# A change to a kernel

A Trainium2 kernel in raw Bass. Each change is traced through the code before it is run; then its result is given, and at the end why.

## The inputs

From the reference program:

~~~python
kernel_name = 'mk_gnn_resnorm_d4_gnn_r64_5759e9'
~~~

The reference program's inputs, by name, type and shape:

~~~text
x: float32 [100000, 32]
src: int32 [25000]
dst: int32 [25000]
edge_attr3_2x32: float32 [25000, 2, 32]
edge_attr_3: float32 [25000, 3]
edge_attr_32: float32 [25000, 32]
edge_weight: float32 [25000]
L0_gnn_w1: float32 [1, 64]
L0_gnn_b1: float32 [64]
L0_gnn_w2: float32 [64, 384]
L0_gnn_b2: float32 [384]
L2_gnn_W1: float32 [96, 64]
L2_gnn_b1: float32 [64]
L2_gnn_W2: float32 [64, 32]
L2_gnn_b2: float32 [32]
L3_gnn_W1: float32 [32, 32]
L3_gnn_b1: float32 [32]
L3_gnn_W2s: float32 [32, 64]
L3_gnn_b2s: float32 [64]
L3_gnn_W2d: float32 [32, 64]
L3_gnn_b2d: float32 [64]
L3_gnn_attn: float32 [1, 2, 32]
~~~

## The kernel

This version passes the check below. Parts that the changes do not touch are left out, as marked.

~~~python
from contextlib import ExitStack
from functools import partial
from math import pi, sqrt
import concourse.bass as bass
from concourse import mybir
N_NODES, FEAT = 100000, 32
N_EDGES = 25000
P = 128
T = -(-N_EDGES // P)
E_PAD = P * T
FULL = N_EDGES // T
EVEN = FULL // 16 * 16
# ... lines 13 to 15 left out
HI = -(-(N_NODES >> LOG_LO) // 16) * 16
# ... lines 17 to 26 left out
ENDS = 8
# ... lines 28 to 33 left out
SLOTS = 2
# ... lines 35 to 43 left out
EARLY = CHUNKS - 1
# ... lines 45 to 50 left out
D_ROWS = 60
D_CHUNKS = N_NODES // (P * D_ROWS)
D_TAIL = N_NODES - D_CHUNKS * P * D_ROWS
TAIL_P, TAIL_ROWS = D_TAIL // 4, 4
NODE_STEPS = 3
N_WEIGHT_LOADS = 20
UNIT_ROWS = 12
D_UNITS = D_ROWS // UNIT_ROWS
PLAIN = 2
X_SLOTS, XP_SLOTS = 2, 3
DST_FIRST = 1
COPIES_FIRST = (4, 2)
PAIRS_PER_COPY = 2
EW_SLOTS = 3
QUADS_AHEAD = 8
# ... lines 66 to 71 stand in the diff
    ALU, ACT, AX = mybir.AluOpType, mybir.ActivationFunctionType, mybir.AxisListType.X
    with ExitStack() as ctx:
        def sb(name, shape, dt=f32):
            return ctx.enter_context(nc.sbuf_tensor(name, shape, dt))
        def sem(name):
            return ctx.enter_context(nc.semaphore(name))
        def dram(name, shape, dt=f32):
            return nc.dram_tensor(name, shape, dt).ap()
        pos_table = dram("pos_table", (HI * P, 1))
# ... lines 81 to 90 left out
        def edge_rows(words, width):
            return words[:, 0:T * width].rearrange("p (t f) -> p t f", f=width)
# ... lines 93 to 101 left out
        def carver(of):
            at = [0]
            def carve(parts, *dims, dt=f32):
# ... lines 105 to 108 left out
                view = of[0:parts, at[0]:at[0] + words]
# ... lines 110 to 161 left out
        end_col = sb("end_col", [P, 32])
# ... lines 163 to 168 left out
        gw2 = sb("gw2", [HF + 1, 2 * HF])
        gtmp = sb("gtmp", [HF + 1, HF])
        attn_rep = sb("attn_rep", [P, HF])
        gw1 = sb("gw1", [P, P])
        gw3 = sb("gw3", [HF + 1, FEAT])
        gb1 = sb("gb1", [P, FEAT])
        gb1c = sb("gb1c", [P, FEAT])
        nodes_w = sb("nodes_w", [P, 2 * P])
        nodes_t = sb("nodes_t", [P, P])
# ... lines 178 to 183 stand in the diff
        src_rows = [sem(f"src_rows_{c}") for c in range(CHUNKS)]
        dst_rows = [sem(f"dst_rows_{c}") for c in range(CHUNKS)]
        pos_rows = sem("pos_rows")
        x_loaded, x_stored = [sem(f"x_loaded_{k}") for k in range(X_SLOTS)], [sem(f"x_stored_{k}") for k in range(XP_SLOTS)]
        node_pos_in, x_copied = sem("node_pos_in"), sem("x_copied")
        var_ready, std_ready = sem("var_ready"), sem("std_ready")
        centered, squared = sem("centered"), sem("squared")
        ends_ready, ends_turned = sem("ends_ready"), sem("ends_turned")
        carry_ready, carry_turned = sem("carry_ready"), sem("carry_turned")
# ... lines 193 to 203 left out
        msg_cleared = sem("msg_cleared")
        zeros_stored, count_ready, count_turned = sem("zeros_stored"), sem("count_ready"), sem("count_turned")
        short_ready = sem("short_ready")
        few_done, more_done, rest_done = sem("few_done"), sem("more_done"), sem("rest_done")
        hop_done, hop_more, hop_rest = sem("hop_done"), sem("hop_more"), sem("hop_rest")
        first_hop_ready, first_hop_out = sem("first_hop_ready"), sem("first_hop_out")
        sums2_in = [sem(f"sums2_in_{c}") for c in range(CHUNKS)]
        short_in = sem("short_in")
        acc_ready = sem("acc_ready")
# ... lines 213 to 219 stand in the diff
        e_cat, e_turned, e_catT = sem("e_cat"), sem("e_turned"), sem("e_catT")
        e_h, e_hT, e_v, e_vused = sem("e_h"), sem("e_hT"), sem("e_v"), sem("e_vused")
        a_cat, a_turned, a_catT, a_mm = sem("a_cat"), sem("a_turned"), sem("a_catT"), sem("a_mm")
        a_act, a_used = sem("a_act"), sem("a_used")
        quad_rows = [[sem(f"quad_rows_{k}_{s}") for s in range(SLOTS)] for k in (3, 4)]
        rf_in = [sem(f"rf_in_{s}") for s in range(SLOTS)]
        exp_req, exp_done = sem("exp_req"), sem("exp_done")
        res_mm, res_used = sem("res_mm"), sem("res_used")
# ... lines 228 to 251 left out
        x_in = cv(P, X_SLOTS, D_ROWS, FEAT)
        cv = carver(A_sum[:].rearrange("p t f -> p (t f)"))
        x_out = cv(P, XP_SLOTS, D_ROWS, FEAT + 1)
        cv = carver(work_flat)
        n_x = cv(P, SLOTS, D_ROWS, FEAT)
        n_o = cv(P, SLOTS, D_ROWS, FEAT)
        n_q = cv(P, SLOTS, D_ROWS, FEAT)
        n_s = cv(P, SLOTS * 4, D_ROWS)
        n_xT = small2[:].rearrange("p a t -> p (a t)")[:, 0:SLOTS * 3 * P].rearrange("p (s w) -> p s w", s=SLOTS)
        cv = carver(A_sum[:].rearrange("p t f -> p (t f)"))
        keys, top, top_i = cv(P, 3, T), cv(P, 3, TOP), cv(P, 3, TOP, dt=i32)
        kept, run, before, run_end, spare = cv(P, T), cv(P, T), cv(P, T), cv(P, T), cv(P, TOP)
# ... lines 264 to 271 left out
        unit = cv(P, T, 5)
# ... lines 273 to 308 left out
        def bcast(ap, n):
            return ap.unsqueeze(len(ap.shape)).to_broadcast(list(ap.shape) + [n])
# ... lines 311 to 314 left out
        def pipeline(eng, *steps, after={}, loop=False, head=0):
            lag = len(steps) - 1
            def turn(i, parity):
                for k, step in enumerate(steps):
                    if step is None or isinstance(i, int) and not 0 <= i - k < QUADS:
                        continue
                    step(i - k, (parity - k) % SLOTS)
            i = 0
            while i < QUADS + lag:
                end = min([t for t in after if t >= i] + [QUADS - 1]) + 1
                pairs = (end - i) // 2
                if loop and i > lag + head and i % 2 == 0 and pairs > 1:
                    with eng.Fori(i // 2, i // 2 + pairs) as pair:
                        turn(pair * 2, 0)
                        turn(pair * 2 + 1, 1)
                    i += 2 * pairs
                else:
                    turn(i, i % 2)
# ... lines 333 to 339 left out
        def quad_of(turn):
            if isinstance(turn, int) and turn < END_QUADS:
                return QUADS - END_QUADS + turn
            return turn - END_QUADS
# ... lines 344 to 349 left out
        HOOKS = dict(soft_max=12, exp_scores=13, weights=13, exp_rows=14, normalise=15, turn=16, take_turned=17, product=18,
                     take_product=19, sums=20, add=21, square=22, variance=23, root=24, scale=25)
        def in_time(hooks):
            after, late = {}, []
            last = QUADS + SLOTS - 1
            timed = [(CHUNK_QUADS * c + HOOKS[name], partial(part, c)) for name, part, chunks in hooks for c in chunks]
# ... lines 356 to 361 left out
        def in_turn(*steps):
            for i in range(CHUNKS + len(steps) - 1):
                for k, step in enumerate(steps):
# ... lines 365 to 371 left out
        NODE_PAIRS = [(0, 3, False), (3, 4, False), (4, 5, False), (5, D_CHUNKS // 2, True)]
        assert D_CHUNKS % 2 == 1 and D_UNITS % 2 == 1
        def node_chunks(eng, body, first, last, tail):
            if first == 0:
                body(0, 0, 0, P, D_ROWS)
                body(1, 0, 1, P, D_ROWS)
                first = 1
            if last > first:
                with eng.Fori(first, last) as i:
                    body(i * 2, i, 0, P, D_ROWS)
                    body(i * 2 + 1, i, 1, P, D_ROWS)
            if tail:
                body(D_CHUNKS - 1, D_CHUNKS // 2, 0, P, D_ROWS)
                body(D_CHUNKS, D_CHUNKS // 2, 1, TAIL_P, TAIL_ROWS)
        def node_rows(ap, c, parts):
            if parts == P:
                return ap[bass.ds(c * (P * D_ROWS), P * D_ROWS), :].rearrange("(p r) f -> p r f", p=P)
            return ap[D_CHUNKS * P * D_ROWS:N_NODES, :].rearrange("(p r) f -> p r f", p=parts)
        def node_units(slot, n_rows):
            if n_rows == TAIL_ROWS:
                return [(0, slot, TAIL_ROWS)]
            return [(j, (slot + j) % SLOTS, UNIT_ROWS) for j in range(D_UNITS)]
        block = ctx.enter_context(nc.Block())
        @block.sync
        def _(sp):
# ... lines 397 to 434 left out
            def x_parts(c):
                return (P, D_ROWS) if c < D_CHUNKS else (TAIL_P, TAIL_ROWS)
            def load_x(c):
                parts, n_rows = x_parts(c)
                if c >= X_SLOTS:
                    sp.wait_ge(x_copied, c - X_SLOTS + 1)
                sp.dma_start(x_in[0:parts, c % X_SLOTS, 0:n_rows, :], node_rows(x, c, parts)).then_inc(x_loaded[c % X_SLOTS], 16)
            def store_x(c):
                parts, n_rows = x_parts(c)
                sp.wait_ge(x_copied, c + 1)
                sp.dma_start(node_rows(x_pos, c, parts), x_out[0:parts, c % XP_SLOTS, 0:n_rows, :]
# ... lines 446 to 455 left out
            full_rows = D_CHUNKS * P * D_ROWS
            sp.dma_start(node_pos[:, 0:D_CHUNKS * D_ROWS].rearrange("p (c r) -> p c r", r=D_ROWS),
                         pos_table[0:full_rows, :].rearrange("(c p r) a -> p c (r a)", p=P, r=D_ROWS)).then_inc(node_pos_in, 16)
            sp.dma_start(node_pos[0:TAIL_P, D_CHUNKS * D_ROWS:D_CHUNKS * D_ROWS + TAIL_ROWS],
                         pos_table[full_rows:N_NODES, :].rearrange("(p r) a -> p (r a)", r=TAIL_ROWS)).then_inc(node_pos_in, 16)
            for c in range(D_CHUNKS + 1):
                store_x(c)
                if c + X_SLOTS <= D_CHUNKS:
                    load_x(c + X_SLOTS)
            def exchange(k, of, order=range(CHUNKS)):
                for i, c in enumerate(order):
                    sp.wait_ge(table_ready, parts_until(k) - CHUNKS + i + 1)
                    sp.dma_start(chunk(tables[k].rearrange(main3, t=T), c), chunk(of, c)).then_inc(table_stored, 16)
            def load_nodes(c, half, slot, parts, n_rows):
                sp.wait_ge(n_turned, c * D_UNITS + D_UNITS)
                sp.dma_start(n_x[0:parts, slot, 0:n_rows, :], node_rows(x, c, parts)).then_inc(n_loaded[slot], 16)
# ... lines 472 to 474 left out
            node_chunks(sp, load_nodes, 0, 1, False)
            exchange(0, tmp_wide)
            ahead = [1] + [last + 1 for _, last, _ in NODE_PAIRS[:2]] + [D_CHUNKS // 2]
            node_chunks(sp, load_nodes, ahead[0], ahead[1], False)
# ... lines 479 to 484 left out
            node_chunks(sp, load_nodes, ahead[1], ahead[2], False)
# ... lines 486 to 490 left out
            node_chunks(sp, load_nodes, ahead[2], ahead[3], True)
# ... lines 492 to 527 left out
        def _(pool):
# ... lines 529 to 594 left out
            for k in range(XP_SLOTS):
                pool.wait_ge(x_stored[k], 16 * len(range(k, D_CHUNKS + 1, XP_SLOTS)))
# ... lines 597 to 660 left out
            for k in (3, 4):
                pool.wait_ge(table_stored, 16 * parts_until(k))
                pool.wait_ge(gather_ok, k + 2)
                for q in range(QUADS):
# ... lines 665 to 673 left out
                    first = 4 * (quad_of(q) if k == 3 else q)
                    gather(lambda t: A_src[:, t, :], tables[k], pos_i, edge_limit, lambda t: here,
                           range(first, first + 4))
            for slot in range(SLOTS):
                pool.wait_ge(n_stored[slot], 16 * (D_CHUNKS // 2 + 1))
            for i, c in enumerate(LAST_ORDER):
# ... lines 680 to 686 left out
        def _(act):
# ... lines 688 to 693 left out
            def norm_steps(of, squares=A_sum, order=range(CHUNKS), scale=1.0 / FEAT, bias=eps_t):
                base = done["norm"] * CHUNKS
                done["norm"] += 1
                def square(i):
                    act.wait_ge(f_centered, base + i + 1)
                    nc.scalar.activation(chunk(squares, order[i]), chunk(of, order[i]), ACT.Square).then_inc(f_squared, 1)
# ... lines 700 to 706 left out
            def next_square(of):
                done["square"] += 1
                act.wait_ge(centered, done["square"])
                nc.scalar.activation(A_sum[:], of[:], ACT.Square).then_inc(squared, 1)
# ... lines 711 to 722 left out
            def copy_x(c):
                parts, n_rows = (P, D_ROWS) if c < D_CHUNKS else (TAIL_P, TAIL_ROWS)
                to = x_out[0:parts, c % XP_SLOTS, 0:n_rows, :]
# ... lines 726 to 731 left out
                nc.scalar.copy(to[:, :, FEAT], node_pos[0:parts, c * D_ROWS:c * D_ROWS + n_rows])
                nc.scalar.copy(to[:, :, 0:FEAT], x_in[0:parts, c % X_SLOTS, 0:n_rows, :]).then_inc(x_copied, 1)
            act.wait_ge(ew_turned, 1)
            nc.scalar.copy(ew_rows[:, 0, :], banks[0][:, 0:P])
            nc.scalar.copy(ew_rows[0:T - P, 1, :], banks[1][0:T - P, 0:P]).then_inc(ew_copied, 1)
# ... lines 737 to 746 left out
            copies = list(range(D_CHUNKS + 1))
# ... lines 748 to 760 left out
                nc.scalar.activation(hidT[:, u % PAIRS_DEEP, :], ew_all[:, q % EW_SLOTS, slot * 2 * P:(slot + 1) * 2 * P], ACT.Relu,
                                     bias=b1col[:], scale=w1col[:]).then_inc(hid_ready, 1)
                if slot == 1 and q + EW_SLOTS < QUADS:
                    act.wait_ge(hid_ready, u + 1 + PAIRS_DEEP)
                    load_ew(q + EW_SLOTS)
                if copies and u % PAIRS_PER_COPY == 1:
                    copy_x(copies.pop(0))
            norm(A_dst, ONE_VAR / FEAT, one_eps)
            act.wait_ge(gather_ok, 2)
# ... lines 770 to 776 stand in the diff
                slot, parts, u = unit_sizes(c, j)
                width = (nr // 4) * parts
# ... lines 779 to 794 stand in the diff
                var, dev = n_s[0:parts, 4 * slot, 0:n_rows], n_s[0:parts, 4 * slot + 1, 0:n_rows]
                def node_root(k, scale, eps):
                    act.wait_ge(n_var, c * 2 + k)
                    nc.scalar.activation(dev, var, ACT.Sqrt, scale=scale, bias=eps[0:parts]).then_inc(n_std, 1)
                def node_square(half):
                    rows = slice(half * (n_rows // 2), (half + 1) * (n_rows // 2))
                    act.wait_ge(n_z, 2 * c + half + 1)
                    nc.scalar.activation(n_q[0:parts, slot, rows, :], n_o[0:parts, slot, rows, :],
                                         ACT.Square).then_inc(n_zsq, 1)
                def node_store():
                    node_root(2, 1.0 / FEAT, eps_t)
                    act.wait_ge(n_out, c + 1)
                    act.dma_start(node_rows(out, c, parts), n_o[0:parts, slot, 0:n_rows, :]).then_inc(n_stored[slot], 16)
                return [lambda: node_root(1, THREE_VAR / FEAT, three_eps), lambda: node_square(0), lambda: node_square(1),
                        node_store]
            def nodes(first, last_pair, tail):
                chunks = list(range(2 * first, 2 * last_pair)) + ([D_CHUNKS - 1, D_CHUNKS] if tail else [])
# ... lines 812 to 826 stand in the diff
            next_root(1.0)
            for window in NODE_PAIRS[1:]:
                nodes(*window)
            next_square(A_src)
            next_root(TWO_VAR / FEAT, two_eps)
            next_root(THREE_VAR / FEAT, three_eps)
            norm(A_dst)
            for slot in range(SLOTS):
                act.wait_ge(n_stored[slot], 16 * (D_CHUNKS // 2 + 1))
            act.sem_inc(e_catT, SLOTS)
            act.sem_inc(e_hT, SLOTS)
            def copy_turned(q, slot):
                act.wait_ge(e_turned, q + (1 + SLOTS))
                act.wait_ge(e_h, q + 1)
                nc.scalar.copy(catT[:, slot, :], banks[slot][0:96, :]).then_inc(e_catT, 1)
# ... lines 842 to 863 left out
            def copy_turned3(q, slot):
                act.wait_ge(a_turned, q + (1 + SLOTS))
                act.wait_ge(a_mm, q + 1)
                nc.scalar.copy(catT3[:, slot, :], banks[slot][0:HF + 1, :]).then_inc(a_catT, 1)
            def slope(q, slot):
# ... lines 869 to 873 left out
                nc.scalar.copy(A_dst[:, bass.ds(q * 4, 4), :], banks[4 + slot][:, 0:P].rearrange("p (t f) -> p t f", f=FEAT)
# ... lines 875 to 890 left out
            def take_turned(width, n):
                act.wait_ge(msg_turned, n)
                if width > 512:
                    nc.scalar.copy(msgT[:, 512:width], banks[7][:, 0:width - 512])
                width = min(width, 512)
                nc.scalar.copy(msgT[:, 0:width], banks[6][:, 0:width]).then_inc(msg_T, 1)
            def take_product(columns, n):
                act.wait_ge(msg_mm, n)
                to = A_msg[:, columns, :].rearrange("p t f -> p (t f)")
                width = min(to.shape[1], 512)
                if to.shape[1] > 512:
                    nc.scalar.copy(to[:, 512:], banks[7][:, 0:to.shape[1] - 512])
                nc.scalar.copy(to[:, 0:width], banks[6][:, 0:width]).then_inc(msg_out, 1)
            def take_sums(c):
# ... lines 905 to 911 left out
                nc.scalar.copy(run_same[:, :, 1:], mid(same[:, columns_of(c)], FEAT))
                nc.scalar.copy(sums_rows[:, 16:], banks[7][:, 0:MSG - 512].rearrange("p (t f) -> p t f", f=FEAT))
                nc.scalar.copy(sums_rows[:, 0:16], banks[6][:].rearrange("p (t f) -> p t f", f=FEAT)).then_inc(msg_out, 1)
            def columns_of(c):
                return slice(c * GATHER_CHUNK, (c + 1) * GATHER_CHUNK)
            first, early = slice(0, ENDS), range(EARLY)
# ... lines 918 to 936 left out
            with act.Else():
# ... lines 938 to 951 left out
                take_product(first, EARLY + 2)
# ... lines 953 to 958 left out
        def _(pe):
            def turn(out_ap, in_ap, n):
                return nc.tensor.transpose(out_ap, in_ap, ident[0:n, 0:n])
            seams = {"n": 0}
            def seam(width):
                seams["n"] += 1
                pe.wait_ge(ends_ready, 3 + seams["n"])
                turn(banks[6][0:width, 0:P], end_col[:, 0:width], P).then_inc(ends_turned, 1)
                pe.wait_ge(carry_ready, seams["n"])
                turn(banks[7][:, 0:width], seam_shift[0:width, :], width).then_inc(carry_turned, 1)
            pe.wait_ge(consts_ready, 1)
            half = HI // 2
            pe.wait_ge(digits_ready, 1)
            for h in range(2):
                nc.tensor.matmul(banks[6 + h][:, 0:half], zero_hot[:], iota16[:, 0:half], start=True, stop=False)
            pe.sem_inc(onehots_used, HIST_SLOTS)
            for i in range(T // GATHER_CHUNK):
                for k in range(HIST_UNITS):
# ... lines 977 to 979 left out
                    for j in range(2):
                        for h in range(2):
                            last = nc.tensor.matmul(banks[6 + h][:, 0:half], lo_hot[:, 2 * slot + j, :],
                                                    hi_hot[:, 2 * slot + j, h * half:(h + 1) * half],
                                                    start=False, stop=False)
                    last.then_inc(onehots_used, 1)
            for h in range(2):
                last = nc.tensor.matmul(banks[6 + h][:, 0:half], zero_hot[:], iota16[:, 0:half], start=False, stop=True)
            last.then_inc(counted, 1)
            pe.wait_ge(loaded_edges, 96)
            turn(banks[0][:, 0:P], ew[:, 0:P], P)
            turn(banks[1][0:T - P, 0:P], ew[:, P:T], P).then_inc(ew_turned, 1)
            pe.wait_ge(count_copied, 1)
            for h in range(2):
                of = node_count[:, h * half:(h + 1) * half]
                nc.tensor.matmul(banks[2 + h][:, 0:half], upto, of, start=True, stop=True)
                last = nc.tensor.matmul(banks[4 + h][:, 0:half], all_ones, of, start=True, stop=True)
            last.then_inc(summed, 1)
            pe.wait_ge(pos_f_ready, 1)
            for k in range(7):
                n = min(P, HI - k * P)
                last = turn(banks[4 + k // 4][0:n, (k % 4) * P:(k % 4 + 1) * P], pos_f[:, k * P:k * P + n], P)
# ... lines 1002 to 1006 left out
            turn(banks[6][0:1, 0:P], end_col[:, 0:1], P).then_inc(ends_turned, 1)
# ... lines 1008 to 1021 left out
                                                w2fold[:], start=True, stop=True)
                    last.then_inc(radial_ready, 1)
            for i in range(SHORT_AFTER * GATHER_CHUNK // 4):
                radial_pair(i)
            pe.wait_ge(count_ready, 1)
            turn(banks[6][0:1, P:2 * P], most_edges[:], P)
            turn(banks[6][0:1, 0:P], spare[:, 0:1], P).then_inc(count_turned, 1)
            for i in range(SHORT_AFTER * GATHER_CHUNK // 4, QUADS):
                radial_pair(i)
# ... lines 1031 to 1061 stand in the diff
                    pe.wait_ge(count_ready, 2)
                    turn(banks[6][0:1, 0:P], end_col[:, 0:1], P).then_inc(count_turned, 1)
            seam(32)
            pe.sem_inc(e_turned, SLOTS)
            pe.sem_inc(e_h, SLOTS)
            pe.sem_inc(e_v, SLOTS)
            def turn_cat(q, slot):
                pe.wait_ge(e_cat, q + 1)
                pe.wait_ge(e_catT, q + 1)
                for j in range(4):
                    last = turn(banks[slot][0:96, j * P:(j + 1) * P], cat[:, slot, j, :], P)
# ... lines 1073 to 1091 left out
            def turn_cat3(q, slot):
                pe.wait_ge(a_cat, q + 1)
                pe.wait_ge(a_catT, q + 1)
                for j in range(4):
                    last = turn(banks[slot][0:HF + 1, j * P:(j + 1) * P], cat3[:, slot, j, :], P)
# ... lines 1097 to 1110 left out
            def turn_messages(first_column, n_quads, n):
# ... lines 1112 to 1114 left out
                for k in range(n_quads):
                    t = first_column + 4 * k
                    last = turn(banks[6 + k // 4][:, k % 4 * P:(k % 4 + 1) * P],
# ... lines 1118 to 1126 left out
            after, late = in_time([("turn", lambda c: turn_messages(c * GATHER_CHUNK, CHUNK_QUADS, c + 1), early),
# ... lines 1128 to 1143 left out
        def _(v):
            ends_reg = []
            count = {"norm": 0, "seq": 0, "root": 0, "square": 0, "ends": 0, "turned": 0, "carry": 0}
            def step(ins):
                count["seq"] += 1
                ins.then_inc(dve_seq, 1)
                v.wait_ge(dve_seq, count["seq"])
# ... lines 1151 to 1161 left out
            def total(o, a, op=ALU.add):
                return v.tensor_reduce(out=o, in_=a, axis=AX, op=op)
# ... lines 1164 to 1168 left out
            def norm_steps(a, make, finish, squares=A_sum, order=range(CHUNKS), centered=False):
                base = count["norm"] * CHUNKS
                count["norm"] += 1
                def center(i):
# ... lines 1173 to 1177 left out
                    step(total(chunk(stat, c), chunk(a, c)))
                    step(ts(chunk(stat, c), chunk(stat, c), -1.0 / FEAT, ALU.mult))
                    tt(chunk(a, c), chunk(a, c), bcast(chunk(stat, c), FEAT), ALU.add).then_inc(f_centered, 1)
                def variance(i):
                    c = order[i]
                    v.wait_ge(f_squared, base + i + 1)
                    total(chunk(stat, c), chunk(squares, c)).then_inc(f_var, 1)
# ... lines 1185 to 1192 left out
            def seam(to, width, state_row, carry_row, mask, op0, op1, first, back=False, columns=None):
                e = 0 if back else to.shape[1] - 1
                count["ends"] += 1
                done(v.tensor_copy(end_col[:, 0:width], to[:, e, :]), ends_ready, count["ends"])
                v.wait_ge(ends_turned, count["ends"])
                w = slice(0, width)
                flip = slice(None, None, -1) if back else slice(None)
                step(v.tensor_tensor_scan(out=seam_state[w, flip], data0=rows[w, state_row, flip],
                                          data1=banks[6][w, 0:P][:, flip], initial=first, op0=op0, op1=op1))
                edge = P - 1 if back else 0
                step(v.memset(seam_shift[w, edge:edge + 1], first))
# ... lines 1204 to 1211 left out
                def add_carry(at):
                    for f in range(width):
                        last = stt(to[:, at, f], mask[:, at], carry[:, f:f + 1], to[:, at, f], op0, op1)
                    step(last)
                def add_carry_few(at):
                    by_mask = carried[:, :, w]
                    step(tt(by_mask, bcast(mask[:, at], width), mid(carry[:, w], ENDS), op0))
# ... lines 1219 to 1229 left out
            def scan(to, of, mask, op0, op1, first, back=False):
                flip = slice(None, None, -1) if back else slice(None)
                for f in range(of.shape[2]):
                    last = v.tensor_tensor_scan(out=to[:, flip, f], data0=mask[:, 0:of.shape[1]][:, flip], data1=of[:, flip, f],
                                                initial=first, op0=op0, op1=op1)
# ... lines 1235 to 1274 left out
            for h, at in enumerate(halves):
# ... lines 1276 to 1279 left out
            for h, at in enumerate(halves):
# ... lines 1281 to 1301 left out
            for k, e in enumerate((T - 1, 0)):
# ... lines 1303 to 1314 left out
            total(end_col[:, 2:3], in_first[:])
            step(total(end_col[:, 3:4], in_final[:]))
            count["ends"] += 1
            done(tt(end_col[:, 0:1], end_col[:, 2:3], end_col[:, 3:4], ALU.max), ends_ready, count["ends"])
            v.wait_ge(ends_turned, count["ends"])
            step(total(end_col[0:1, 1:2], banks[6][0:1, 0:P], ALU.max))
            step(v.tensor_copy(n_ends[:], end_col[0:1, 1:2]))
# ... lines 1322 to 1330 left out
            step(total(most_edges[:], std[:], ALU.max))
            v.wait_ge(loaded_edges, 96)
            step(tt(rel_sq, rel_t, rel_t, ALU.mult))
            root(total(stat[:], rel_sq))
            for to, of in ((0, 1), (1, 2), (2, 0), (3, 1), (4, 2)):
                ins = tt(unit[:, :, to], rel_t[:, :, of], std[:], ALU.mult)
# ... lines 1337 to 1366 left out
            for w, n in ((gw1, P), (gw3, HF + 1)):
                step(total(end_col[0:n, 0:1], w[0:n, :]))
                step(ts(end_col[0:n, 0:1], end_col[0:n, 0:1], -1.0 / FEAT, ALU.mult))
                if w is gw3:
                    step(ts(gw3[:], gw3[:], end_col[0:n, 0:1], ALU.add))
                else:
                    for k in range(4):
                        q = slice(32 * k, 32 * k + 32)
                        ins = ts(gw1[q, q], gw1[q, q], end_col[q, 0:1], ALU.add)
                    step(ins)
            step(total(end_col[:, 0:1], gb1[:]))
            step(ts(end_col[:, 0:1], end_col[:, 0:1], -1.0 / FEAT, ALU.mult))
            step(ts(gb1c[:], gb1[:], end_col[:, 0:1], ALU.add))
# ... lines 1380 to 1383 left out
            def make_short():
# ... lines 1385 to 1417 left out
                done(total(spare[:, 0:1], kept), count_ready, 1)
                v.wait_ge(count_turned, 1)
                step(total(spare[0:1, 8:10], banks[6][0:1, 0:2 * P].rearrange("p (a b) -> p a b", a=2), ALU.max))
# ... lines 1421 to 1469 left out
            for c in range(CHUNKS):
# ... lines 1471 to 1473 left out
                n3 = unit[:, cols, 0:3].unsqueeze(2).to_broadcast([P, GATHER_CHUNK, 8, 3])
                a4 = vec_a.rearrange("p t (v i) -> p t v i", i=3)
                def n_rows(k):
                    return bcast(unit[:, cols, k:k + 3], 8)
# ... lines 1478 to 1485 left out
                step(total(ff[:, :, 8:16], a4))
                step(tt(crossed, n_rows(1), f_rows(2), ALU.mult))
                step(tt(a4r, n_rows(2), f_rows(1), ALU.mult))
                step(tt(crossed, crossed, a4r, ALU.subtract))
                for i in range(GATHER_CHUNK // 4):
                    for slot in range(SLOTS):
# ... lines 1492 to 1496 left out
                        at, two = bass.ds(t_in, 2), all_banks[:, first_bank:first_bank + 2, :]
# ... lines 1498 to 1508 left out
                    for slot in range(SLOTS):
                        v.wait_ge(radial_used, i * 2 + (c * GATHER_CHUNK // 2 + slot + 1 + PAIRS_DEEP))
                        at, mine = bass.ds(i * 4 + 2 * slot, 2), prod[:, 2 * slot:2 * slot + 2, :]
                        total(path_sums[:, at, :], mine.rearrange("p j (a b) -> p j a b", b=16)).then_inc(prod_used, 1)
                v.wait_ge(prod_used, (c + 1) * GATHER_CHUNK // 2 + SLOTS)
                n_first = unit[:, cols, 0:3].unsqueeze(2).to_broadcast([P, GATHER_CHUNK, 8, 3])
# ... lines 1515 to 1536 left out
            def nodes(c, half, slot, parts, n_rows):
                n_unit = len(node_units(slot, n_rows))
                def s(k):
                    return n_s[0:parts, 4 * slot + k, 0:n_rows]
                o, q = n_o[0:parts, slot, 0:n_rows, :], n_q[0:parts, slot, 0:n_rows, :]
                var, dev, r = s(0), s(1), s(2)
                def nroot(k, ins):
                    done(ins, n_var, c * 2 + k)
                    v.wait_ge(n_std, c * 2 + k)
                    nstep(v.reciprocal(r, dev))
                n_in = [0]
                def nstep(ins):
                    n_in[0] += 1
# ... lines 1550 to 1556 stand in the diff
                    tt(o[:, rows, :], o[:, rows, :], mid(gb1c[0:parts], n_rows // 2), ALU.add).then_inc(n_z, 1)
                v.wait_ge(n_zsq, 2 * c + 1)
                total(var[:, halves[0]], q[:, halves[0], :])
                v.wait_ge(n_zsq, 2 * c + 2)
                nroot(2, total(var[:, halves[1]], q[:, halves[1], :]))
                assert n_in[0] == NODE_STEPS
                done(tt(o, o, bcast(r, FEAT), ALU.mult), n_out, c + 1)
            n = v.value_load(n_short[0:1, 0:1], min_val=0, max_val=T)
            def first_hop(width):
                a_sum, by = A_sum[:, 0:width, :], bcast(dinv_short[:, 0:width], FEAT)
                v.tensor_copy(idx_next[:], msg_wide[:, :, FEAT].bitcast(i32))
                step(scan(a_sum, msg_wide[:, 0:width, 0:FEAT], same_short, ALU.mult, ALU.add, 0.0))
# ... lines 1569 to 1574 stand in the diff
                step(tt(kept2, kept2, ends_row, ALU.max))
                step(v.memset(kept2[:, 0:1], 1.0))
                done(total(end_col[:, 0:1], kept2), count_ready, 2)
                ts(keys2[:, 0, :], slot_key, 32767.0, ALU.add)
                step(ts(idx_f, idx_f, 32767.0, ALU.min))
                step(tt(keys2[:, 0, :], keys2[:, 0, :], idx_f, ALU.subtract))
                step(scan1(run2, kept2, same_short[:, 0:FEW]))
                step(ts(flag2, run2, 1.0, ALU.is_equal))
                step(stt(flag2, edges_in, 2.0, flag2, ALU.mult, ALU.add))
                tt(keys2[:, 1, :], slot_key, flag2, ALU.add)
                step(tt(keys2[:, 2, :], slot_key, end_column, ALU.add))
                step(tt(keys2, keys2, mid(kept2, 3), ALU.mult))
                step(scan1(row2, kept2, slot_ones))
                step(ts(row2, row2, row_base[:], ALU.add, float(-1 - SKIP), ALU.add))
# ... lines 1589 to 1594 stand in the diff
                        ins = v.max(out=top2[:, k, at], in_=keys2[:, k, :])
                    step(ins)
                    for k in range(3):
                        ins = v.match_replace(out=keys2[:, k, :], in_to_replace=top2[:, k, at], in_values=keys2[:, k, :],
                                              imm_value=0.0)
                    step(ins)
                step(v.tensor_copy(top2_i, top2))
                few = slice(0, FEW2)
                step(ts(bits2, top2_i[:, 0, :], 32767, ALU.bitwise_and))
# ... lines 1604 to 1634 left out
                v.tensor_copy(dinv2[:, few], std[:, few])
                v.tensor_copy(idx2[:, few], idx2_new)
                step(v.memset(msg_wide[:, few, :], 0.0))
                v.memset(msg_wide[:, few, FEAT].bitcast(i32), SKIP).then_inc(gather_ok, 1)
                done(v.tensor_copy(stat[:, few], dinv2[:, few]), table_ready, parts_until(1))
            def second_hop(width, to_table):
                acc, by = A_tmp[:, 0:width, :], bcast(dinv2[:, 0:width], FEAT)
                v.tensor_copy(idx2[:, 0:width], msg_wide[:, 0:width, FEAT].bitcast(i32))
                step(scan(acc, msg_wide[:, 0:width, 0:FEAT], same2, ALU.mult, ALU.add, 0.0))
# ... lines 1644 to 1649 stand in the diff
                    v.wait_ge(table_stored, 16 * parts_until(2))
                    v.memset(A_msg[:, 0:width, :], 0.0).then_inc(gather_ok, 1)
            def third_hop(width):
# ... lines 1653 to 1658 stand in the diff
            v.wait_ge(few_done, 16 * FEWEST)
            v.wait_ge(short_in, 1)
            v.wait_ge(msg_cleared, 1)
            before_it = dict(count)
            seq_after = count["seq"] + 100
            with v.If(n > FEW):
# ... lines 1665 to 1670 stand in the diff
                first_hop(FEW)
                second_list()
                v.sem_inc(dve_seq, seq_after - count["seq"])
            assert count["seq"] < seq_after
            count.update(before_it)
# ... lines 1676 to 1683 stand in the diff
            seq_after = count["seq"] + 10
            with v.If(n2 > FEW2):
                use_short_list()
                v.sem_inc(dve_seq, seq_after - count["seq"])
            count.update(before_it)
            with v.Else():
                use_second_list()
                v.sem_inc(dve_seq, seq_after - count["seq"])
            count["seq"] = seq_after
            for k, hop in ((1, lambda width: second_hop(width, A_msg[:] if width == T else A_msg[:, FEW:FEW + FEW2, :])),
                           (2, third_hop)):
                node_chunks(v, nodes, *NODE_PAIRS[k])
# ... lines 1696 to 1703 left out
            node_chunks(v, nodes, *NODE_PAIRS[3])
            step(total(stat[:], A_src[:]))
# ... lines 1706 to 1717 left out
            done(total(stat[:], A_sum[:]), var_ready, count["root"])
# ... lines 1719 to 1736 left out
            for slot in range(SLOTS):
                v.wait_ge(n_stored[slot], 16 * (D_CHUNKS // 2 + 1))
# ... lines 1739 to 1742 left out
            def bring_rows(turn, slot):
                q = quad_of(turn)
                v.wait_ge(e_turned, turn + 1)
                v.tensor_copy(cat[:, slot, :, 32:64], quad(A_sum, q))
                v.tensor_copy(cat[:, slot, :, 64:96], quad(A_tmp, q))
                v.wait_ge(quad_rows[0][slot], turn * 32 + (64 - 32 * slot))
                tt(cat[:, slot, :, 0:32], quad(A_src, q), bcast(r1[:, bass.ds(q * 4, 4)], FEAT), ALU.mult).then_inc(e_cat, 1)
            def take(turn, slot):
                q = quad_of(turn)
                starts = isinstance(turn, int) and turn in (0, END_QUADS)
                rows_q = A_src[:, bass.ds(q * 4, 4), :]
                tt(rows_q, rows_q, bcast(r3[:, bass.ds(q * 4, 4)], FEAT), ALU.mult)
                v.wait_ge(e_v, turn + (1 + SLOTS))
                for j in range(4):
# ... lines 1757 to 1764 left out
                    done(ins, e_vused, turn * 4 + (j + 1 + 4 * SLOTS))
# ... lines 1766 to 1819 left out
            def score(q, slot):
# ... lines 1821 to 1827 left out
                total(quad_max[:, slot], en_rf, ALU.max)
                done(tt(leaky[:, slot], leaky[:, slot], mid(attn_rep[:], 4), ALU.mult), a_weighed, q + 1)
                tt(en_rf, en_rf, bcast(quad_max[:, slot], FEAT), ALU.subtract)
                total(quad(pair_a, q), leaky[:, slot].rearrange("p t (h f) -> p t h f", h=HEADS)).then_inc(a_used, 1)
            def forward(to, of, mask, lo, hi, op0, op1, first):
                for h in range(HEADS):
                    so_far = to[:, lo - 1, h:h + 1] if lo else first
# ... lines 1835 to 1848 left out
            def normalise(rows, columns, sums_to, n):
                v.wait_ge(w_exp, n)
                step(total(sums_to, heads(rows)))
# ... lines 1852 to 1920 left out
            first, early, by_chunk = slice(0, ENDS), range(EARLY), []
# ... lines 1922 to 1927 left out
            with v.If(long_reg > ENDS):
# ... lines 1929 to 1946 left out
                for n, c in enumerate((EARLY, *early)):
# ... lines 1948 to 1962 left out
            with v.Else():
# ... lines 1964 to 1977 left out
                normalise(first_rows, first, alpha[:, GATHER_CHUNK:, :], EARLY + 2)
                add_up(at, EARLY + 1)
                add_up(first, EARLY + 2)
# ... lines 1981 to 2004 left out
~~~

## The check

Each version is built for the chip and then run in the instruction-level simulator with its race detector on. The run must end, and the outputs must be finite and agree with the reference within bounds. A version can fail by a data race, a semaphore race, a deadlock, NaN or inf, wrong values, a read of memory that it has not written, or a refusal by the build. The simulator fills memory that was never written with NaN and refuses most reads of bytes that still belong to an earlier tile.

## Change 1, to the kernel above

~~~diff
--- before.py
+++ after.py
@@ -66,6 +66,7 @@
 SLACK_PAIRS, PAIRS_CAP = 14, 84
 SLACK_HOTS = 30
 PAIRS_DEEP = 3
+NODE_DEEP, NODE_LAG = 3, 2
 def gnn_kernel(nc, x, src, dst, r_feat, rel, edge_attr, edge_weight, w1, b1, w2, b2,
                m_w1, m_b1, m_w2, m_b2, g_w1, g_b1, g_w2s, g_b2s, g_w2d, g_b2d, attn, out):
     f32, i32, f16 = mybir.dt.float32, mybir.dt.int32, mybir.dt.float16
@@ -178,6 +179,8 @@
         zero_hot = sb("zero_hot", [P, P], f16)
         all_banks = ctx.enter_context(nc.psum_tensor("bank", [P, 8, 512], f32))
         banks = [all_banks[:, b, :] for b in range(8)]
+        def node_products(i, w):
+            return banks[2 + i % NODE_DEEP * 2 + w]
         loaded_dst, loaded_src, loaded_edges = sem("loaded_dst"), sem("loaded_src"), sem("loaded_edges")
         loaded_w, pads_ready = sem("loaded_w"), sem("pads_ready")
         pool_seq, consts_ready, dve_seq = sem("pool_seq"), sem("consts_ready"), sem("dve_seq")
@@ -213,7 +216,7 @@
         sums_in = [sem(f"sums_in_{c}") for c in range(CHUNKS)]
         n_loaded = [sem(f"n_loaded_{s}") for s in range(SLOTS)]
         n_turned, n_xt, n_mm = sem("n_turned"), sem("n_xt"), sem("n_mm")
-        n_bank = sem("n_bank")
+        n_bank, seam_taken = sem("n_bank"), sem("seam_taken")
         n_var, n_std, n_z, n_zsq, n_out = sem("n_var"), sem("n_std"), sem("n_z"), sem("n_zsq"), sem("n_out")
         n_stored = [sem(f"n_stored_{s}") for s in range(SLOTS)]
         ea_in = sem("ea_in")
@@ -770,7 +773,7 @@
             nc.scalar.copy(msg_wide[:, FEW:T, 0:FEAT], same[:, 0:1].unsqueeze(2).to_broadcast([P, T - FEW, FEAT])).then_inc(msg_cleared, 1)
             next_root(1.0)
             act.sem_inc(n_xt, SLOTS)
-            act.sem_inc(n_bank, SLOTS)
+            act.sem_inc(n_bank, NODE_DEEP)
             def unit_sizes(c, j):
                 return c % SLOTS, P if c < D_CHUNKS else TAIL_P, c * D_UNITS + j
             def bring_rows(c, j, s, nr):
@@ -779,16 +782,16 @@
                 act.wait_ge(n_turned, u + (1 + SLOTS * D_UNITS))
                 act.wait_ge(n_mm, u + 1)
                 nc.scalar.copy(n_xT[:, s, 0:width], banks[s][:, 0:width]).then_inc(n_xt, 1)
-            def take_products(c, j, s, nr):
+            def take_products(i, c, j, s, nr):
                 slot, parts, u = unit_sizes(c, j)
                 n, r = nr * FEAT, j * UNIT_ROWS
                 act.wait_ge(n_mm, u + (1 + SLOTS))
                 nc.scalar.activation(n_q[0:parts, slot, r:r + nr, :].rearrange("p r f -> p (r f)"),
-                                     banks[2 + s][0:parts, 0:n], ACT.Square)
+                                     node_products(i, 0)[0:parts, 0:n], ACT.Square)
                 if j == 0 and c >= SLOTS:
                     act.wait_ge(n_stored[slot], c // SLOTS * 16)
                 nc.scalar.copy(n_o[0:parts, slot, r:r + nr, :].rearrange("p r f -> p (r f)"),
-                               banks[4 + s][0:parts, 0:n]).then_inc(n_bank, 1)
+                               node_products(i, 1)[0:parts, 0:n]).then_inc(n_bank, 1)
             def node_norms(c):
                 slot = c % SLOTS
                 parts, n_rows = (P, D_ROWS) if c < D_CHUNKS else (TAIL_P, TAIL_ROWS)
@@ -812,15 +815,16 @@
                 units = [(c, *unit) for c in chunks
                          for unit in node_units(c % SLOTS, D_ROWS if c < D_CHUNKS else TAIL_ROWS)]
                 norms = []
-                for i in range(len(units) + 1):
+                for i in range(len(units) + NODE_LAG):
                     if i < len(units):
                         bring_rows(*units[i])
                     if norms:
                         norms.pop(0)()
-                    if i:
-                        take_products(*units[i - 1])
-                    if i and (i == len(units) or units[i][0] != units[i - 1][0]):
-                        norms += node_norms(units[i - 1][0])
+                    k = i - NODE_LAG
+                    if k >= 0:
+                        take_products(k, *units[k])
+                        if k + 1 == len(units) or units[k + 1][0] != units[k][0]:
+                            norms += node_norms(units[k][0])
                 for part in norms:
                     part()
             nodes(*NODE_PAIRS[0])
@@ -1031,31 +1035,39 @@
             seam(32)
             pe.sem_inc(n_mm, SLOTS)
             pe.sem_inc(n_turned, SLOTS * D_UNITS)
-            def nodes(c, half, slot, parts, n_rows):
-                pe.wait_ge(n_loaded[slot], half * 16 + 16)
-                units = node_units(slot, n_rows)
-                def turn_rows(j, s, nr):
+            def nodes(window, first, last_pair, tail):
+                chunks = list(range(2 * first, 2 * last_pair)) + ([D_CHUNKS - 1, D_CHUNKS] if tail else [])
+                units = [(c, *unit) for c in chunks
+                         for unit in node_units(c % SLOTS, D_ROWS if c < D_CHUNKS else TAIL_ROWS)]
+                def turn_rows(c, j, s, nr):
+                    slot, parts = c % SLOTS, P if c < D_CHUNKS else TAIL_P
+                    if j == 0:
+                        pe.wait_ge(n_loaded[slot], c // SLOTS * 16 + 16)
                     pe.wait_ge(n_xt, c * D_UNITS + (j + 1))
                     for k in range(nr // 4):
                         r = j * UNIT_ROWS + 4 * k
                         last = turn(banks[s][:, k * parts:(k + 1) * parts],
                                     n_x[0:parts, slot, r:r + 4, :].rearrange("p r f -> p (r f)"), parts)
                     last.then_inc(n_turned, 1)
-                turn_rows(*units[0])
-                for j, s, nr in units:
-                    if j + 1 < len(units):
-                        turn_rows(*units[j + 1])
-                    u = c * D_UNITS + j
+                def products(i, c, j, s, nr):
+                    parts, u = P if c < D_CHUNKS else TAIL_P, c * D_UNITS + j
                     pe.wait_ge(n_xt, u + (1 + SLOTS))
                     pe.wait_ge(n_bank, u + 1)
                     for k in range(nr // 4):
                         for w in range(2):
-                            last = nc.tensor.matmul(banks[2 + 2 * w + s][0:parts, k * P:(k + 1) * P],
+                            last = nc.tensor.matmul(node_products(i, w)[0:parts, k * P:(k + 1) * P],
                                                     n_xT[:, s, k * parts:(k + 1) * parts],
                                                     nodes_w[:, w * P:(w + 1) * P], start=True, stop=True)
                     last.then_inc(n_mm, 1)
-            for first, last_pair, tail in NODE_PAIRS:
-                node_chunks(pe, nodes, first, last_pair, tail)
+                turn_rows(*units[0])
+                for i, unit in enumerate(units):
+                    if i + 1 < len(units):
+                        turn_rows(*units[i + 1])
+                    if i == NODE_DEEP - 1 and window:
+                        pe.wait_ge(seam_taken, window)
+                    products(i, *unit)
+            for window, (first, last_pair, tail) in enumerate(NODE_PAIRS):
+                nodes(window, first, last_pair, tail)
                 if not tail:
                     seam(32)
                 if first == 0:
@@ -1550,7 +1562,7 @@
                     ins.then_inc(node_seq, 1)
                     v.wait_ge(node_seq, c * NODE_STEPS + n_in[0])
                 halves = [slice(half * (n_rows // 2), (half + 1) * (n_rows // 2)) for half in range(2)]
-                v.wait_ge(n_bank, c * D_UNITS + (n_unit + SLOTS))
+                v.wait_ge(n_bank, c * D_UNITS + (n_unit + NODE_DEEP))
                 nroot(1, total(var, q))
                 nstep(tt(o, o, bcast(r, FEAT), ALU.mult))
                 for rows in halves:
@@ -1569,6 +1581,10 @@
                 seam(a_sum, FEAT, 0, 1, in_first_short, ALU.mult, ALU.add, 0.0)
                 done(tt(a_sum, a_sum, by, ALU.mult), first_hop_ready, 1)
                 tt(tmp_wide[:, 0:width, 0:FEAT], a_sum, by, ALU.mult)
+            def take_count():
+                v.wait_ge(count_turned, 2)
+                step(total(end_col[0:1, 1:2], banks[6][0:1, 0:P], ALU.max))
+                v.sem_inc(seam_taken, 1)
             def second_list():
                 step(v.tensor_copy(idx_f, idx_next[:, 0:FEW]))
                 step(ts(kept2, idx_f, SKIP / 2, ALU.is_lt))
@@ -1589,6 +1605,7 @@
                 step(ts(run2, run2, 0.0, ALU.is_gt))
                 step(tt(row2, row2, run2, ALU.mult))
                 ts(tmp_wide[:, 0:FEW, FEAT].bitcast(i32), row2, float(SKIP), ALU.add)
+                take_count()
                 for r in range(FEW2 // 8):
                     at = slice(8 * r, 8 * r + 8)
                     for k in range(3):
@@ -1644,6 +1661,7 @@
                 if width == FEW2:
                     v.memset(A_msg[:, 0:width, :], 0.0).then_inc(gather_ok, 1)
                 seam(acc, FEAT, 0, 1, in_first2, ALU.mult, ALU.add, 0.0)
+                v.sem_inc(seam_taken, 1)
                 step(tt(acc, acc, by, ALU.mult))
                 done(tt(to_table, acc, by, ALU.mult), table_ready, parts_until(2))
                 if width == T:
@@ -1653,6 +1671,7 @@
                 acc, msg, by = A_tmp[:, 0:width, :], A_msg[:, 0:width, :], bcast(dinv2[:, 0:width], FEAT)
                 step(scan(msg, msg, same2, ALU.mult, ALU.add, 0.0))
                 seam(msg, FEAT, 0, 1, in_first2, ALU.mult, ALU.add, 0.0)
+                v.sem_inc(seam_taken, 1)
                 step(tt(msg, msg, by, ALU.mult))
                 done(tt(acc, acc, msg, ALU.add), acc_ready, 1)
             node_chunks(v, nodes, *NODE_PAIRS[0])
@@ -1665,6 +1684,7 @@
                 first_hop(T)
                 step(v.memset(stat[:], 1.0))
                 done(v.memset(end_col[:, 0:1], float(T)), count_ready, 2)
+                take_count()
                 v.sem_inc(dve_seq, seq_after - count["seq"])
             count.update(before_it)
             with v.Else():
@@ -1676,8 +1696,6 @@
             for name in ("ends", "carry"):
                 count[name] += 1
             count["seq"] = seq_after
-            v.wait_ge(count_turned, 2)
-            step(total(end_col[0:1, 1:2], banks[6][0:1, 0:P], ALU.max))
             root(v.tensor_copy(n_short2[:], end_col[0:1, 1:2]))
             n2 = v.value_load(n_short2[0:1, 0:1], min_val=0, max_val=T)
             before_it = dict(count)
~~~

### Trace

**1. The hunks in order.**
- Constants `NODE_DEEP, NODE_LAG = 3, 2` are added.
- `node_products(i, w)` is `banks[2 + i % NODE_DEEP * 2 + w]`, so the pairs are 2/3, 4/5 and 6/7.
- A new semaphore `seam_taken` is created.
- ACT pre-increments `n_bank` by 3 instead of 2.
- `take_products` reads the pair of the local index i.
- ACT's loop lags two units, not one.
- PE's `nodes` is unrolled per window, and its turn lookahead crosses chunks. It waits on `seam_taken` at i == 2 when `window` is not 0.
- DVE waits `n_unit + NODE_DEEP`.
- `take_count` moves the bank 6 count read into both branches of the first hop.
- `second_hop` and `third_hop` increment `seam_taken`.

**2. Sizes.** 128·60 = 7680, so D_CHUNKS = 13, the tail is 160 rows, TAIL_P = 40 and D_UNITS = 5. Window 0 holds chunks 0–5 (30 units), windows 1 and 2 hold 10 units each, and window 3 holds chunks 10–13 (16 units). The global u is c·5+j, up to 65. The unit slot s is (c+j)%2, which equals u%2. The tail has u = 65 and s = 1, which agrees.

**3. Does `n_bank` protect a pair within a window?** Product u waits `n_bank >= u + 1`. With 3 given in advance, units 0..u-3 have been taken. Local i and i-3 share a pair, so unit 3 waits for 4, meaning unit 0 was taken. Three slots match a depth of three.

**4. Does the restart of i break that?** Window 1's last unit is u = 39, i = 9, pair 2/3. Window 2's first is u = 40, i = 0, also pair 2/3. Its wait, `n_bank >= 41`, covers only units up to 37, so by itself the count is too weak.
PE runs `seam(32)` between the windows, and that waits `ends_ready`. DVE raises it in `second_hop`, after `node_chunks(v, nodes, *NODE_PAIRS[k])`. Chunk 7 there waits `c * D_UNITS + (n_unit + NODE_DEEP)` = 43, which is all 40 units plus 3. So ACT's reads are finished before PE enters the seam. The same seam covers 0→1 and 2→3, and also orders the seam's own writes to banks 6 and 7 after ACT's reads of those banks.

**5. Can products overwrite a seam result that DVE still reads?** The first product on 6/7 in a window is i = 2, and just before it stands `pe.wait_ge(seam_taken, window)`.
- Window 1 needs 1. `take_count` raises it after `step(total(... banks[6] ...))`. `step` waits on `dve_seq`, so the read is complete, and the `first_hop` seam came earlier on DVE.
- Window 2 needs 2, raised after `seam(acc, ...)`.
- Window 3 needs 3, raised after `seam(msg, ...)`.

`sem_inc` is not attached to an engine instruction, and the Trainium skill's PSUM page warns that such an increment is no completion signal. The printed carry paths contain `step(last)`, a wait on completion. The seam's closing lines are partly left out, but every printed result there goes through `step`.
Each branch raises `seam_taken` once, and DVE alone raises it, so no wait can be met by another source.

**6. Window 0 has no such wait.** Unit 2 writes banks 6 and 7 after the pre-loop `seam(32)`. What orders DVE's reads of that seam before it? Unit 2 waits `n_bank >= 3` and `n_xt >= 5`. ACT grants the `n_bank` credits only at `act.sem_inc(n_bank, NODE_DEEP)`, after `next_root(1.0)`, which follows a DVE `root`. If that root comes after the DVE seam, the order holds. The DVE lines for this seam and root are left out. This place remains the open one; nothing printed shows it failing.

**7. Does the lookahead across chunks hang?** `turn_rows` of chunk c+1 waits its `n_loaded`. SP's load of chunk c+1 waits `n_turned >= 5(c+1)+5`, with 10 given, so it needs chunk c-1 turned. No product of chunk c is needed. `half` and `c // SLOTS` agree: chunks 12 and 13 both give 6.
SP has `exchange(0)` before chunk 2's load. DVE runs window 0 as one call, so table 0 must already be ready before it.

**8. The PE and ACT loops.** PE issues turn 0, turn 1, product 0, turn 2, product 1. Turn i+1 needs bring i-1. Product i needs bring i and take i-3. ACT's bring i needs turn i and `n_mm >= u + 1`, that is product i-2; before it ACT has done take i-3. Product i-2 needs bring i-2 and take i-5. There is no cycle. After the last bring, two more trips take the remaining units.

**9. ACT's norms.** A chunk ending at k = 4 adds norms at i = 6, and they are popped at i = 7..10. The next chunk's norms are added at i = 11. Chunk c+2's first write of `n_q[slot]` is at i = 12, after `node_store` of chunk c waited `n_out`, so DVE's reads of `n_q` are over. For the tail, chunk 11's norms are popped at i = 12..15, and chunk 13 is taken at i = 17 with `n_stored` 6·16. DVE's last wait is 65+1+3 = 69, and the total is 66+3.

**10. `take_count` moved.** In both branches `count_ready` reaches 2 before it, and PE has turned the count by then. `end_col[0:1, 1:2]` must survive until `n_short2` is copied. The printed remainder of `second_list` does not write it, though lines 1604–1634 are left out. `dve_seq` gains one step, under `assert count["seq"] < seq_after` with 100 reserved. The removed wait on `count_turned` is now met inside both branches.

**11. Legality.** Units are 12·32 = 384 fp32 columns, within one bank. ACT reads PSUM, and PE writes it with `start=True`. After window 3 the next PE `seam(32)` waits `ends_ready`. DVE can reach that only after window 3's nodes, otherwise the passing version could not have ended.

**12. Forecast.** The ring of three, the restart and the semaphore counts all close. The riskiest new access is the product at i = 2 into banks 6/7. In windows 1–3 `pe.wait_ge(seam_taken, window)` closes it; in window 0 it rests on ACT's credits after `next_root(1.0)`. A pass is expected, and a data race there is the main alternative.

Verdict before the run: it passes the check (chance of passing: 74 in 100).

### Result

The version passed the check. It also gave the right result on a Trainium2 chip.

## Why change 1 passed

A near version failed with a data race:

~~~text
PsumBankConflict: PSUM bank conflict (core 0): Activation READ(bank) and the earlier PE WRITE(bank) both use PSUM bank 0, partitions 0-31, and nothing orders them: the earlier instruction is PE instruction #622 and engine Activation is only synchronized with PE instructions through #621.
Prior Instruction I-6901 :  PE Matmult wait:S[n_xt]>=2 out=[dt.float32@bank_set+384:[[4096, 128], [1, 128]]] in=[dt.float32@ident_set:[[128, 128], [1, 128]], dt.float32@work_set+384:[[12544, 128], [1, 128]]] start_tensor_calc=True stop_tensor_calc=True is_transpose=True tile_size=(128, 128) tile_position=(0, 0) 
[cut]
~~~

From that version to this one (the hunks that bear on the fault; 11 others are left out):

~~~diff
--- before.py
+++ after.py
@@ -68,5 +68,4 @@
 PAIRS_DEEP = 3
 NODE_DEEP, NODE_LAG = 3, 2
-UNIT_WORDS = UNIT_ROWS * FEAT
 def gnn_kernel(nc, x, src, dst, r_feat, rel, edge_attr, edge_weight, w1, b1, w2, b2,
                m_w1, m_b1, m_w2, m_b2, g_w1, g_b1, g_w2s, g_b2s, g_w2d, g_b2d, attn, out):
@@ -181,10 +180,6 @@
         all_banks = ctx.enter_context(nc.psum_tensor("bank", [P, 8, 512], f32))
         banks = [all_banks[:, b, :] for b in range(8)]
-        node_banks = all_banks[:].rearrange("p b w -> p (b w)")
-        def node_turned(s):
-            return node_banks[:, s * UNIT_WORDS:(s + 1) * UNIT_WORDS]
-        def node_products(u, w):
-            at = (SLOTS + u % NODE_DEEP * 2 + w) * UNIT_WORDS
-            return node_banks[:, at:at + UNIT_WORDS]
+        def node_products(i, w):
+            return banks[2 + i % NODE_DEEP * 2 + w]
         loaded_dst, loaded_src, loaded_edges = sem("loaded_dst"), sem("loaded_src"), sem("loaded_edges")
         loaded_w, pads_ready = sem("loaded_w"), sem("pads_ready")
@@ -787,15 +782,15 @@
                 act.wait_ge(n_turned, u + (1 + SLOTS * D_UNITS))
                 act.wait_ge(n_mm, u + 1)
-                nc.scalar.copy(n_xT[:, s, 0:width], node_turned(s)[:, 0:width]).then_inc(n_xt, 1)
-            def take_products(c, j, s, nr):
+                nc.scalar.copy(n_xT[:, s, 0:width], banks[s][:, 0:width]).then_inc(n_xt, 1)
+            def take_products(i, c, j, s, nr):
                 slot, parts, u = unit_sizes(c, j)
                 n, r = nr * FEAT, j * UNIT_ROWS
                 act.wait_ge(n_mm, u + (1 + SLOTS))
                 nc.scalar.activation(n_q[0:parts, slot, r:r + nr, :].rearrange("p r f -> p (r f)"),
-                                     node_products(u, 0)[0:parts, 0:n], ACT.Square)
+                                     node_products(i, 0)[0:parts, 0:n], ACT.Square)
                 if j == 0 and c >= SLOTS:
                     act.wait_ge(n_stored[slot], c // SLOTS * 16)
                 nc.scalar.copy(n_o[0:parts, slot, r:r + nr, :].rearrange("p r f -> p (r f)"),
-                               node_products(u, 1)[0:parts, 0:n]).then_inc(n_bank, 1)
+                               node_products(i, 1)[0:parts, 0:n]).then_inc(n_bank, 1)
             def node_norms(c):
                 slot = c % SLOTS
@@ -1052,8 +1047,8 @@
                     for k in range(nr // 4):
                         r = j * UNIT_ROWS + 4 * k
-                        last = turn(node_turned(s)[:, k * parts:(k + 1) * parts],
+                        last = turn(banks[s][:, k * parts:(k + 1) * parts],
                                     n_x[0:parts, slot, r:r + 4, :].rearrange("p r f -> p (r f)"), parts)
                     last.then_inc(n_turned, 1)
-                def products(c, j, s, nr):
+                def products(i, c, j, s, nr):
                     parts, u = P if c < D_CHUNKS else TAIL_P, c * D_UNITS + j
                     pe.wait_ge(n_xt, u + (1 + SLOTS))
~~~

Two places could break.

The first is the transposes, which run one unit ahead of ACT's copy. Unit 1's turn waits `n_xt` 2, met by the two credits alone, so ACT may still be copying unit 0. `banks[s]` keeps them apart: bank 1 against bank 0. Unit 2 returns to bank 0 only at `n_xt` 3, after unit 0's copy.

The near version packed units at 384 words, so `node_turned(1)` began at word 384, inside the 512-word bank 0. The message shows that write: `wait:S[n_xt]>=2`, `bank_set+384`, PE #622, with Activation synchronised through #621. The reader is likely `bring_rows`'s copy of unit 0. The rule comes from the message and the Trainium skill's PSUM page: two engines collide per bank and quadrant, even at disjoint columns.

The second is the cost of whole banks. Eight packed areas take 3072 words, banks 0 to 5; three whole-bank pairs reach banks 6 and 7, which the seams use. In windows 1 to 3, `pe.wait_ge(seam_taken, window)` before unit 2 orders those writes after DVE's printed reads. A missing wait there was not run.

The trace in hindsight. The forecast was right. Steps 4 and 5 decided the banks 6/7 side. Recounted: 30, 10, 10 and 16 units; chunk 7's wait 35+5+3 = 43; the last wait 65+1+3 = 69; product 40 alone covers units up to 37.

The trace has one gap: it never tested unit u+1's turn against ACT's copy of unit u, which `banks[s]` separates and which the near version broke. Step 11 noted only that 384 columns fit one bank.

Step 6 (window 0), part of step 5 (the seam's end) and step 10 (`end_col`) rested on left-out lines. The simulator's pass shows no race or wrong value there on its run; the chip run gave the right result.

To carry over. When PSUM buffers shared by PE and ACT are packed or moved, map each one to its 512-word banks and check every pair that can be in flight together by bank, not by column. Where a ring grows into banks with another user, find the wait that follows that user's last read.
